# A change to a kernel

A Trainium2 kernel in raw Bass. Each change is traced through the code before it is run; then its result is given, and at the end why.

## The inputs

From the reference program:

~~~python
kernel_name = 'mk_macaron_d1_jaxref_r4_01ad4f'
~~~

The reference program's inputs, by name, type and shape:

~~~text
L0_attn_hidden_states: float32 [2, 2048, 256]
L0_attn_Wq: float32 [512, 256]
L0_attn_bq: float32 [512]
L0_attn_Wk: float32 [512, 256]
L0_attn_bk: float32 [512]
L0_attn_Wv: float32 [512, 256]
L0_attn_bv: float32 [512]
L0_attn_Wo: float32 [256, 512]
L0_attn_bo: float32 [256]
L0_ffn_w_gate: float32 [704, 256]
L0_ffn_w_up: float32 [704, 256]
L0_ffn_w_down: float32 [256, 704]
~~~

## The kernel

This version passes the check below. Parts that the changes do not touch are left out, as marked.

~~~python
from contextlib import ExitStack
import numpy as np
import concourse.bass as bass
from concourse import mybir
F32 = mybir.dt.float32
F32R = mybir.dt.float32r
ALU = mybir.AluOpType
ACT = mybir.ActivationFunctionType
AX_X = mybir.AxisListType.X
P = 128
BLOCK = 16
SIX = 6.0
# ... lines 13 to 18 left out
def macaron_kernel(nc, x_in, wq, bq, wk, bk, wv, bv, wo, bo, w_gate, w_up, w_down, out):
    T, D = x_in.shape
    I = w_gate.shape[0]
    E = wq.shape[0]
    B = 2
    S = T // B
    NT = T // P
    NS = S // P
    KD = D // P
# ... lines 28 to 30 left out
    Z = I + D
    ZB = Z // BLOCK
    HB = I // BLOCK
    HK = I // P
    HR = I - HK * P
    NG = S // 512
    ROOT = float(np.sqrt(D))
    SCALE = 1.0 / float(np.sqrt(D))
    LEAD = 4
# ... lines 40 to 43 left out
    with ctx:
        def sb(name, shape, dt=F32, at=ctx):
            return at.enter_context(nc.sbuf_tensor(name, shape, dt))
# ... lines 47 to 60 left out
        rk_row = sb("rk_row", [P, D])
# ... lines 62 to 65 left out
        nmean = sb("nmean", [P, NT])
        nmean_s = sb("nmean_s", [P, NT])
        var = sb("var", [P, NT])
        nmr = sb("nmr", [P, NT])
        st_junk = sb("st_junk", [P, 2, D])
        rstd = sb("rstd", [P, NT])
# ... lines 72 to 74 left out
        r_all = sb("r_all", [P, NT])
        ffn = ExitStack()
        z = sb("z", [P, Z], at=ffn)
        y = sb("y", [P, Z], at=ffn)
        yabs = sb("yabs", [P, Z], at=ffn)
        rounded = sb("rounded", [P, Z], at=ffn)
        grid = sb("grid", [P, Z], at=ffn)
        zq = sb("zq", [P, Z + HR], at=ffn)
        silu = sb("silu", [P, I], at=ffn)
        amax = sb("amax", [P, ZB], at=ffn)
# ... lines 85 to 94 stand in the diff
        wq_s = sb("wq_s", [P, KE, D], at=ffn)
# ... lines 96 to 101 stand in the diff
        bvB = sb("bvB", [P, KE, P], at=ffn)
        bo_row = sb("bo_row", [P, D], at=ffn)
        ffn.close()
        wy = (y[:, 0:I], z[:, 0:I])
        wabs = (yabs[:, 0:I], silu[:])
        wrnd = rounded[:, 0:I]
        wgrid = (grid[:, 0:I], zq[:, 0:I])
        att = ExitStack()
        k_hi = sb("k_hi", [P, KD, S], F32R, at=att)
        k_lo = sb("k_lo", [P, KD, S], F32R, at=att)
# ... lines 112 to 118 left out
        xn = sb("xn", [P, 4, D], at=att)
        junk = probs[:, 0:4 * D].rearrange("p (a d) -> p a d", d=D)
# ... lines 121 to 132 left out
        bank2 = ps("bank2", [P, 2, 512])
        bank_a = ps("bank_a", [P, 512])
# ... lines 135 to 144 left out
        aw = {k: sem("aw_" + k) for k in ("bcast", "woT", "woT_s", "prod", "m_f", "prod_s", "lo", "small",
                                          "small_s")}
        stat_set, mv_done, q_stats, q_rstd, q_nmr = (sem("stat_set"), sem("mv_done"), sem("q_stats"),
                                                     sem("q_rstd"), sem("q_nmr"))
        total_done, nmean_done, stats_done = sem("total_done"), sem("nmean_done"), sem("stats_done")
        var_eps, rstd_done, nmr_done = sem("var_eps"), sem("rstd_done"), sem("nmr_done")
        gu_done, silu_done, gu_read, xn_done = sem("gu_done"), sem("silu_done"), sem("gu_read"), sem("xn_done")
# ... lines 152 to 155 left out
        dn_done, down_done, delta_done, x_new = sem("dn_done"), sem("down_done"), sem("delta_done"), sem("x_new")
        rb_done, kn_done, r_done, kT_done, khi_done, klo_done = (sem("rb_done"), sem("kn_done"), sem("r_done"), sem("kT_done"),
                                                        sem("khi_done"), sem("klo_done"))
# ... lines 159 to 165 left out
        o_done, or_done, of_done, ri_done, x_att = (sem("o_done"), sem("or_done"), sem("of_done"),
                                                    sem("ri_done"), sem("x_att"))
        stored = sem("stored")
        block = ctx.enter_context(nc.Block())
        def blocks(ap):
# ... lines 171 to 178 stand in the diff
            with eng.Fori(LEAD, NT - 6, 2) as c:
                step(c, 0)
                step(c + 1, 1)
            for c in range(NT - 6, NT + 4):
                step(c, c % 2)
        def transposed(i, ch):
            return bank4[:, ch, :] if isinstance(i, int) and i == NS - 1 else bank2[:, ch % 2, :]
        def tile_rounds(eng, step):
            step(0)
            step(1)
            with eng.Fori(2, NS - 1) as i:
# ... lines 190 to 195 stand in the diff
            for j in range(0, GT, 4):
                tiles = range(j, min(j + 4, GT))
                cols = slice(j * P, (tiles[-1] + 1) * P)
                for kd in range(KD):
                    yield ([wraw[:, t * D + kd * P:t * D + (kd + 1) * P] for t in tiles],
                           w1_hi[:, kd, cols], w1_lo[:, kd, cols], -(-(tiles[-1] + 1) * D // I))
            for k in range(0, HK + 1, 2):
# ... lines 203 to 212 left out
        def _(sp):
# ... lines 214 to 220 left out
            sp.dma_start(wraw[0:HR, 5 * D:6 * D], w_gate[5 * P:I, :]).then_inc(w1_in, 16)
# ... lines 222 to 243 left out
        def _(pool):
# ... lines 245 to 250 left out
            def inverse_std(t, n):
                pool.wait_ge(stats_done, n + 1)
                nc.gpsimd.tensor_tensor(out=var[:, bass.ds(t, 1)], in0=var[:, bass.ds(t, 1)],
                                        in1=eps_all[:, bass.ds(t, 1)], op=ALU.add).then_inc(var_eps, 1)
                pool.wait_ge(var_eps, n + 1)
                nc.gpsimd.tensor_tensor(out=rstd[:, bass.ds(t, 1)], in0=var[:, bass.ds(t, 1)],
                                        in1=mhalf[:, bass.ds(t, 1)], op=ALU.pow).then_inc(rstd_done, 1)
                pool.wait_ge(rstd_done, n + 1)
                nc.gpsimd.tensor_tensor(out=nmr[:, bass.ds(t, 1)], in0=nmean[:, bass.ds(t, 1)],
                                        in1=rstd[:, bass.ds(t, 1)], op=ALU.mult).then_inc(nmr_done, 1)
            pool.wait_ge(half_set, 2)
            def quarter_std(n):
# ... lines 263 to 267 left out
                nc.gpsimd.tensor_tensor(out=nmr[:, q], in0=nmean[:, q], in1=rstd[:, q],
                                        op=ALU.mult).then_inc(q_nmr, 1)
            quarter_std(0)
            for i in range(NW):
# ... lines 272 to 276 left out
                if i >= 4:
                    for half in range(2):
                        last = nc.gpsimd.tensor_tensor(
                            out=blocks(wst[:, i - 4, half * HR:(half + 1) * HR]),
                            in0=blocks(wgrid[i % 2][:, HK * P:I]),
                            in1=spread(wsm[:, 2, i * HB + HK * P // BLOCK:(i + 1) * HB], HR // BLOCK), op=ALU.mult)
                last.then_inc(wc["q"], 1)
            def attention_weights(c):
                if c == NT - 4:
                    pool.wait_ge(b_in, 16 * 4)
# ... lines 287 to 293 stand in the diff
                    if f or between(c, 1 - LEAD, NT - 1):
                        pool.wait_ge(T_done, k - 1)
                    pieces = []
                    if between(c, -LEAD, NT - LEAD - 1):
                        pieces += [(I, Z, Z + HR - D)]
                    if between(c, 0, NT - 1):
                        pieces += [(0, I, 0), (I - HR, I, I)]
                    for lo, hi, to in pieces:
                        nb = (hi - lo) // BLOCK
                        last = nc.gpsimd.tensor_tensor(out=blocks(zq[:, to:to + hi - lo]), in0=blocks(grid[:, lo:hi]),
                                                       in1=spread(s_neg[:, par, lo // BLOCK:hi // BLOCK], nb),
                                                       op=ALU.mult)
                    last.then_inc(zq_done, 1)
                def step(c, par):
                    if between(c, 1 - LEAD, NT):
                        quantised(c - 1, 1 - par)
                    if between(c, 0, NT - LEAD - 1):
                        pool.wait_ge(inv_done, NCH * f + c + LEAD + 1)
                        nc.gpsimd.tensor_tensor(out=blocks(y[:, I:Z]), in0=blocks(z[:, I:Z]),
                                                in1=spread(s_inv[:, HB:ZB], D // BLOCK),
                                                op=ALU.mult).then_inc(yx_done, 1)
                    if f == 0 and isinstance(c, int) and -4 < c < 0:
                        quarter_std(c + 4)
                    if between(c, 3, NT + 2):
                        pool.wait_ge(down_done, NT * f + c - 2)
                        if f or between(c, 4, NT + 2):
                            pool.wait_ge(x_new, NT * f + c - 3)
                        nc.gpsimd.tensor_tensor(out=delta[:], in0=down[:, 1 - par, 0, :], in1=down[:, 1 - par, 1, :],
                                                op=ALU.add).then_inc(delta_done, 1)
                        pool.wait_ge(delta_done, NT * f + c - 2)
                        nc.gpsimd.tensor_tensor(out=x[:, c - 3, :], in0=x[:, c - 3, :], in1=delta[:],
                                                op=ALU.add).then_inc(x_new, 1)
                    if f == 0 and between(c, 4, NT + 3):
# ... lines 327 to 336 stand in the diff
                    nc.gpsimd.tensor_tensor(out=x[:, bass.ds(t, 4), :], in0=x[:, bass.ds(t, 4), :],
                                            in1=bias_row[:].unsqueeze(1).to_broadcast([P, 4, D]),
                                            op=ALU.add).then_inc(xb_done, 1)
                for g in range(NG):
                    pool.wait_ge(vhi_done, b * NG + (g + 1))
                    nc.gpsimd.tensor_tensor(out=v_hl[:, 4 * g:4 * g + 4, D:], in0=v_f[:],
                                            in1=v_hl[:, 4 * g:4 * g + 4, 0:D].bitcast(F32),
# ... lines 344 to 352 stand in the diff
                dve.wait_ge(x_in_s[n], 16)
                tiles = range(n * NT // 4, (n + 1) * NT // 4)
                q = slice(tiles[0], tiles[-1] + 1)
# ... lines 356 to 361 left out
                nc.vector.tensor_scalar(out=nmean[:, q], in0=mv[:, q, 0], scalar1=-1.0, scalar2=None,
                                        op0=ALU.mult).then_inc(q_stats, 1)
                nc.vector.tensor_scalar(out=var[:, q], in0=mv[:, q, 1], scalar1=EPS, scalar2=None,
                                        op0=ALU.add).then_inc(q_stats, 1)
            quarter_statistics(0)
            def weight_scales(n, first, last):
# ... lines 368 to 371 left out
                nc.vector.tensor_scalar(out=wsm[:, 1, c], in0=wsm[:, 0, c], scalar1=TINY * SIX, scalar2=INV_SIX_UP,
                                        op0=ALU.max, op1=ALU.mult).then_inc(wc["up"], 1)
                nc.vector.tensor_scalar(out=wsm[:, 2, c], in0=wsm[:, 0, c], scalar1=TINY * SIX, scalar2=-1.0 / SIX,
                                        op0=ALU.max, op1=ALU.mult).then_inc(wc["neg"], 1)
# ... lines 376 to 387 left out
            for i in range(NW):
# ... lines 389 to 397 left out
                nc.vector.scalar_tensor_tensor(out=wrnd, in0=wabs[i % 2], scalar=ROUND,
                                               in1=wy[i % 2], op0=ALU.max,
                                               op1=ALU.add).then_inc(wc["rnd"], 1)
# ... lines 401 to 403 left out
                nc.vector.scalar_tensor_tensor(out=wgrid[i % 2], in0=wabs[i % 2], scalar=ROUND,
                                               in1=wrnd, op0=ALU.max,
                                               op1=ALU.subtract).then_inc(wc["grid"], 1)
            dve.wait_ge(aw["prod_s"], 1)
            nc.vector.tensor_tensor(out=m_lo[:], in0=bank2[:, 0, :].rearrange("p (a d) -> p a d", d=D),
                                    in1=m_hi[:].bitcast(F32), op=ALU.subtract).then_inc(aw["lo"], 1)
            dve.wait_ge(aw["prod_s"], 2)
            nc.vector.tensor_tensor(out=nv[:, :, D:], in0=bank2[:, 1, :].rearrange("p (a d) -> p a d", d=D),
                                    in1=nv[:, :, 0:D].bitcast(F32), op=ALU.subtract).then_inc(aw["lo"], 1)
            def attention_weights(c):
                if c == NT + 2:
                    dve.wait_ge(aw["m_f"], 2)
                    nc.vector.tensor_tensor(out=bias_row[:], in0=bank4[:, 3, 0:D], in1=bo_row[:],
# ... lines 417 to 423 stand in the diff
                                            op=ALU.mult).then_inc(gu_read, 1)
                def step(c, par):
                    k = NCH * f + c + LEAD + 1
                    if between(c, -LEAD, NT - 1):
                        lo, hi = part(c)
                        n = slice(lo // BLOCK, hi // BLOCK)
                        if between(c, -LEAD, NT - LEAD - 1):
                            dve.wait_ge(xn_done, NT * f + c + LEAD + 1)
# ... lines 432 to 436 left out
                        nc.vector.tensor_scalar(out=s_up[:, n], in0=amax[:, n], scalar1=TINY * SIX,
                                                scalar2=INV_SIX_UP, op0=ALU.max, op1=ALU.mult).then_inc(up_done, 1)
                        if f or between(c, 2 - LEAD, NT - 1):
                            dve.wait_ge(zq_done, k - 2)
                        nc.vector.tensor_scalar(out=s_neg[:, par, n], in0=amax[:, n], scalar1=TINY * SIX,
                                                scalar2=-1.0 / SIX, op0=ALU.max, op1=ALU.mult).then_inc(neg_done, 1)
# ... lines 443 to 445 left out
                        if lo == I:
                            nc.vector.tensor_tensor(out=blocks(y[:, I:Z]), in0=blocks(z[:, I:Z]),
                                                    in1=spread(s_inv[:, HB:ZB], D // BLOCK),
                                                    op=ALU.mult).then_inc(yx_done, 1)
                        else:
                            nc.vector.tensor_tensor(out=blocks(y[:, 0:I]), in0=blocks(z[:, 0:I]),
                                                    in1=spread(s_inv[:, 0:HB], HB),
                                                    op=ALU.mult).then_inc(y_done, 1)
# ... lines 454 to 458 left out
                    if between(c, -LEAD, NT - 1):
                        if hi == Z:
                            dve.wait_ge(yx_done, NT * f + c + LEAD + 1)
                        dve.wait_ge(abs_done, k)
                        nc.vector.scalar_tensor_tensor(out=rounded[:, lo:hi], in0=yabs[:, lo:hi], scalar=ROUND,
                                                       in1=y[:, lo:hi], op0=ALU.max,
                                                       op1=ALU.add).then_inc(rnd_done, 1)
                        dve.wait_ge(rnd_done, k)
                        if f or between(c, 1 - LEAD, NT - 1):
                            dve.wait_ge(zq_done, k - 1)
                        nc.vector.scalar_tensor_tensor(out=grid[:, lo:hi], in0=yabs[:, lo:hi], scalar=ROUND,
                                                       in1=rounded[:, lo:hi], op0=ALU.max,
# ... lines 471 to 515 stand in the diff
                        q_lower(0)
                    dve.wait_ge(vr_done, k)
                    if g:
                        dve.wait_ge(vlo_done, k - 1)
# ... lines 520 to 529 stand in the diff
                dve.wait_ge(rb_done, b + 1)
                def maximum(i, ch):
                    dve.wait_ge(s_done, (b * NS + i) * 4 + (ch + 1))
                    nc.vector.reduce_max(m4[:, ch:ch + 1], bank4[:, ch, :], AX_X).then_inc(mc_done, 1)
                def shift_of(i):
# ... lines 535 to 538 left out
                    nc.vector.scalar_tensor_tensor(out=shift[:], in0=m1[:],
                                                   scalar=r_all[:, bass.ds(b * NS + i, 1)],
                                                   in1=r_all[:, bass.ds(b * NS + i, 1)], op0=ALU.add,
                                                   op1=ALU.subtract).then_inc(sh_done, 1)
                    dve.wait_ge(sh_done, n)
                    nc.vector.tensor_scalar(out=nbias[:], in0=shift[:], scalar1=-SCALE, scalar2=None,
                                            op0=ALU.mult).then_inc(nb_done, 1)
                def p_lower(i, ch):
                    dve.wait_ge(phi_done, (b * NS + i) * 4 + (ch + 1))
                    nc.vector.tensor_tensor(out=pT_lo[:, 4 * ch:4 * ch + 4, :],
                                            in0=transposed(i, ch).rearrange("p (a q) -> p a q", q=P),
                                            in1=pT_hi[:, 4 * ch:4 * ch + 4, :].bitcast(F32),
                                            op=ALU.subtract).then_inc(plo_done, 1)
                def take_sum(i):
                    if between(i, 1, NS - 1):
                        dve.wait_ge(x_att, b * NS + i)
                    dve.wait_ge(exp_done, b * NS + i + 1)
                    nc.vector.reciprocal(rinv[:], rsum[:]).then_inc(ri_done, 1)
                def finish(i):
                    n = b * NS + i + 1
                    dve.wait_ge(or_done, n)
                    nc.vector.tensor_tensor(out=o_f[:], in0=bank_a[:, 0:D], in1=o_r[:],
                                            op=ALU.add).then_inc(of_done, 1)
                    dve.wait_ge(of_done, n)
                    dve.wait_ge(ri_done, n)
                    if isinstance(i, int) and i == 0:
                        dve.wait_ge(xb_done, (b + 1) * NG)
                    nc.vector.scalar_tensor_tensor(out=x[:, b * NS + i, :], in0=o_f[:], scalar=rinv[:],
                                                   in1=x[:, b * NS + i, :], op0=ALU.mult,
                                                   op1=ALU.add).then_inc(x_att, 1)
                def tile_round(i):
# ... lines 570 to 573 left out
                            p_lower(i - 1, ch)
                    if between(i, 1, NS):
                        take_sum(i - 1)
                    if between(i, 0, NS - 1):
# ... lines 578 to 588 stand in the diff
            nc.scalar.activation(neg_ident[:], ident[:], ACT.Copy, scale=-1.0).then_inc(neg_set, 1)
            def move_group(n):
                _, hi_dst, lo_dst, _ = groups[n]
                act.wait_ge(wc["T"], n + 1)
                nc.scalar.activation(hi_dst, group_bank(n, hi_dst), ACT.Copy).then_inc(wc["hi"], 1)
                if 0 < n < G1:
                    lower_group(n - 1)
            def lower_group(n):
                _, hi_dst, lo_dst, _ = groups[n]
                act.wait_ge(wc["sub"], n + 1)
                nc.scalar.activation(lo_dst, group_bank(n, hi_dst), ACT.Copy).then_inc(wc["lo"], 1)
            moved = 0
            for i in range(NW):
# ... lines 602 to 604 left out
                nc.scalar.activation(wabs[i % 2], wy[i % 2], ACT.Abs, scale=ROUND).then_inc(wc["abs"], 1)
                if i == 1:
                    act.wait_ge(aw["prod"], 1)
                    nc.scalar.activation(m_hi[:], bank2[:, 0, :].rearrange("p (a d) -> p a d", d=D),
                                         ACT.Copy).then_inc(aw["prod_s"], 1)
                if i == 2:
                    for n, bank in enumerate((bank2[:, 1, :], bank_a[:])):
                        act.wait_ge(aw["woT"], n + 1)
                        nc.scalar.activation(woT[:, 2 * n:2 * n + 2, :].rearrange("p a d -> p (a d)"), bank,
                                             ACT.Copy).then_inc(aw["woT_s"], 1)
                if i == 4:
                    act.wait_ge(aw["prod"], 2)
                    nc.scalar.activation(nv[:, :, 0:D], bank2[:, 1, :].rearrange("p (a d) -> p a d", d=D),
                                         ACT.Copy).then_inc(aw["prod_s"], 1)
# ... lines 619 to 622 left out
            def down_upper():
                for n in range(G1, len(groups)):
                    move_group(n)
            def down_lower():
                for n in range(G1, len(groups)):
                    lower_group(n)
            def statistics(t, n):
                nc.scalar.activation(st_junk[:, 0, :], x[:, t, :], ACT.Identity,
                                     accum_out=total[:, bass.ds(t, 1)]).then_inc(total_done, 1)
                act.wait_ge(total_done, n + 1)
                nc.scalar.activation(nmean[:, bass.ds(t, 1)], total[:, bass.ds(t, 1)], ACT.Copy, scale=-1.0 / D)
                nc.scalar.activation(nmean_s[:, bass.ds(t, 1)], total[:, bass.ds(t, 1)], ACT.Copy,
                                     scale=-1.0 / D / ROOT).then_inc(nmean_done, 1)
                act.wait_ge(nmean_done, n + 1)
                nc.scalar.activation(st_junk[:, 1, :], x[:, t, :], ACT.Square, scale=1.0 / ROOT,
                                     bias=nmean_s[:, bass.ds(t, 1)], accum_out=var[:, bass.ds(t, 1)]).then_inc(stats_done, 1)
            def attention_weights(c):
# ... lines 640 to 653 stand in the diff
                        act.wait_ge(gu_read, NT * f + t)
                    nc.scalar.activation(silu[:], gu[:, 0:I], ACT.Silu).then_inc(silu_done, 1)
                def step(c, par):
                    k = NCH * f + c + LEAD + 1
                    bank = bank2[:].rearrange("p a (n t) -> p (a n) t", t=P)
                    if between(c, -LEAD, NT - 1):
# ... lines 660 to 662 left out
                        if hi == Z:
                            act.wait_ge(yx_done, NT * f + c + LEAD + 1)
                        nc.scalar.activation(yabs[:, lo:hi], y[:, lo:hi], ACT.Abs, scale=ROUND).then_inc(abs_done, 1)
                    if isinstance(c, int) and c == -2:
                        silu_gate(0)
                    if between(c, 1 - LEAD, NT):
                        t = slice(0, HK + 1 + KD) if between(c, 1, NT) else slice(HK, HK + KD)
                        act.wait_ge(T_done, k - 1)
                        nc.scalar.activation(T_hi[:, 1 - par, t, :], bank[:, t, :], ACT.Copy).then_inc(hi_done, 1)
                    if between(c, 2, NT + 1):
                        act.wait_ge(dn_done, NT * f + c - 1)
                        if f or between(c, 4, NT + 1):
                            act.wait_ge(x_new, NT * f + c - 3)
# ... lines 676 to 682 stand in the diff
                        last = nc.scalar.activation(T_lo[:, 1 - par, t, :], bank[:, t, :], ACT.Copy)
                        if between(c, 1, NT):
                            last = nc.scalar.activation(T_hi[HR:P, 1 - par, HK + KD, :], bank[HR:P, HK + KD, :], ACT.Copy)
                        last.then_inc(lo_done, 1)
                    if f == 0 and between(c, 3, NT + 2):
                        act.wait_ge(x_new, c - 2)
                        statistics(c - 3, c - 3)
                    if between(c, -1, NT - 3):
# ... lines 691 to 710 stand in the diff
                    if g == NG - 1:
                        act.wait_ge(qT_done, k - 1)
                        q_upper(0)
# ... lines 714 to 720 stand in the diff
                    for e, q_bank in enumerate((bank_a, bank_b)):
                        last = nc.scalar.activation(qT[:, e, cols], q_bank[:], ACT.Identity, bias=bqk[:, e:e + 1],
                                                    scale=1.0)
                    last.then_inc(qT_done, 1)
                def exponentials(i):
                    act.wait_ge(nb_done, b * NS + i + 1)
                    nc.scalar.activation(probs[:], bank4[:].rearrange("p a n -> p (a n)"), ACT.Exp,
                                         bias=nbias[:], scale=SCALE, accum_out=rsum[:]).then_inc(exp_done, 1)
                def p_upper(i, ch):
                    act.wait_ge(pT_done, (b * NS + i) * 4 + (ch + 1))
                    nc.scalar.activation(pT_hi[:, 4 * ch:4 * ch + 4, :].rearrange("p a q -> p (a q)"),
                                         transposed(i, ch), ACT.Copy).then_inc(phi_done, 1)
                def out_right(i):
                    act.wait_ge(o_done, b * NS + i + 1)
                    nc.scalar.activation(o_r[:], bank_a[:, D:], ACT.Copy).then_inc(or_done, 1)
                def tile_round(i):
                    if between(i, 1, NS):
                        for ch in range(4):
                            p_upper(i - 1, ch)
                    if between(i, 0, NS - 2):
                        act.wait_ge(s_done, (b * NS + i) * 4 + 4)
# ... lines 742 to 749 stand in the diff
                        new_statistics(NS - 1)
                def new_statistics(i):
# ... lines 752 to 759 stand in the diff
                return nc.tensor.transpose(dst, src, ident[:])
            def transpose_to(dst, src, first):
                return nc.tensor.matmul(dst, lhsT=src, rhs=ident[:], is_transpose=True, start=first, stop=True,
# ... lines 763 to 772 left out
            last.then_inc(aw["prod"], 1)
            pe.wait_ge(wo_in, 16)
            for n, bank in enumerate((bank2[:, 1, :], bank_a[:])):
# ... lines 776 to 779 left out
                last.then_inc(aw["woT"], 1)
            pe.wait_ge(aw["woT_s"], 2)
# ... lines 782 to 808 left out
            def down_transposes():
                for n in range(G1, len(groups)):
                    transpose_group(n)
            def down_less_upper():
                for n in range(G1, len(groups)):
                    weight_lower(n)
            def attention_weights(c):
                if c == NT - 2:
                    pe.wait_ge(aw["bcast"], 1)
                    product(bank_a[:, 0:D], bkB, wq_s).then_inc(aw["m_f"], 1)
                if c == NT:
# ... lines 820 to 824 left out
                    last.then_inc(aw["m_f"], 1)
# ... lines 826 to 834 left out
            def project_down(par):
                for k in range(HK + 1):
                    nc.tensor.matmul(dn[:], lhsT=T_hi[:, par, k if k < HK else HK + KD, :],
                                     rhs=wd_hl[:, k, :], start=k == 0, stop=False)
                for k in range(HK):
# ... lines 840 to 846 stand in the diff
                    if between(c, 1 - LEAD, NT):
                        pe.wait_ge(lo_done, k - 1)
                    if isinstance(c, int) and c == 1 - LEAD:
                        if f:
                            pe.wait_ge(gu_read, NT)
                        else:
                            pe.wait_ge(wc["lo"], G1)
                        gate_up(1 - par)
                    if between(c, -LEAD, NT - 1):
                        pe.wait_ge(zq_done, k)
                        cols = x_cols
                        if between(c, 0, NT - 1):
                            cols = [(n, n * P) for n in range(HK)] + x_cols + [(HK + KD, HK * P)]
                        for m, (n, col) in enumerate(cols):
                            last = transpose_to(bank2[:, n // 4, (n % 4) * P:(n % 4 + 1) * P],
                                                zq[:, col:col + P], m == 0 or n == 4)
                        last.then_inc(T_done, 1)
                    if between(c, 1, NT):
                        if f or between(c, 2, NT):
                            pe.wait_ge(down_done, NT * f + c - 1)
                        if f == 0 and isinstance(c, int) and c == 1:
                            pe.wait_ge(wc["lo"], len(groups))
                        project_down(1 - par)
                    if between(c, -LEAD, NT - 1):
                        pe.wait_ge(hi_done, k)
                        if between(c, 0, NT - 1):
                            for bank in range(2):
                                last = nc.tensor.matmul(bank2[:, bank, :], lhsT=neg_ident[:],
                                                        rhs=T_hi[:, par, 4 * bank:4 * bank + 4, :],
                                                        start=False, stop=True, skip_group_check=True)
                        else:
                            last = nc.tensor.matmul(bank2[:, 1, P:3 * P], lhsT=neg_ident[:],
                                                    rhs=T_hi[:, par, HK:HK + KD, :],
                                                    start=False, stop=True, skip_group_check=True)
                        last.then_inc(sub_done, 1)
                    if between(c, 2 - LEAD, NT - LEAD):
                        pe.wait_ge(gu_read, NT * f + c + 3)
# ... lines 884 to 901 stand in the diff
                    pe.wait_ge(klo_done, k)
                    if g:
                        pe.wait_ge(vf_done, k - 1)
                    for a in range(4):
                        t = slice(g * 512 + a * P, g * 512 + (a + 1) * P)
                        for kd in range(KD):
                            nc.tensor.matmul(bank4[:, a, :], lhsT=k_hi[:, kd, t], rhs=nv[:, kd, :],
                                             start=kd == 0, stop=False)
                            last = nc.tensor.matmul(bank4[:, a, D:], lhsT=k_lo[:, kd, t], rhs=nv[:, kd, 0:D],
# ... lines 911 to 917 stand in the diff
                        terms = [(m, kk, kd) for kd in range(KD)
                                 for m, kk in ((m_hi, k_hi), (m_hi, k_lo), (m_lo, k_hi))]
                        for n, (m, kk, kd) in enumerate(terms):
                            last = nc.tensor.matmul(q_bank[:], lhsT=m[:, kd, e * P:(e + 1) * P], rhs=kk[:, kd, cols],
                                                    start=n == 0, stop=n == len(terms) - 1)
                    last.then_inc(q_done, 1)
                def scores(i, ch):
                    cols = slice(ch * 512, (ch + 1) * 512)
# ... lines 926 to 938 left out
                def weighted_values(i):
                    if isinstance(i, int) and i == 0:
                        pe.wait_ge(vlo_done, (b + 1) * NG)
                    if between(i, 1, NS - 1):
                        pe.wait_ge(of_done, b * NS + i)
# ... lines 944 to 951 left out
                def tile_round(i):
# ... lines 953 to 955 left out
                        pe.wait_ge(exp_done, b * NS + i)
                    for ch in range(4):
                        if between(i, 0, NS - 1):
# ... lines 959 to 969 stand in the diff
    import concourse.bacc as _bacc
    from concourse.bass_utils import run_bass_kernel_spmd as _run
    nc = _bacc.Bacc("TRN2", target_bir_lowering=False, num_devices=1)
# ... lines 973 to 983 left out
~~~

## The check

Each version is built for the chip and then run in the instruction-level simulator with its race detector on. The run must end, and the outputs must be finite and agree with the reference within bounds. A version can fail by a data race, a semaphore race, a deadlock, NaN or inf, wrong values, a read of memory that it has not written, or a refusal by the build. The simulator fills memory that was never written with NaN and refuses most reads of bytes that still belong to an earlier tile. The race detector takes semaphore waits and drains, with what follows from them, as order. Queue order serves between TensorE's matmuls and transposes, except in the row-tile case below; on another engine it does not order a compute instruction's write after an earlier compute instruction's read, whatever the distance. It also counts as data races, when nothing orders them, two engines on one PSUM bank and 32-partition quadrant, reads included; two matmuls from different row tiles of one tiling mode into one bank and quadrant; and two Pool instructions in which different Q7 cores both read or both write the same 16 partitions, the cores being counted from each operand's start partition. A wait on an engine's compute instruction covers its earlier compute instructions. Most reads of SBUF or PSUM bytes last written under another tensor's name are refused, padding included.

## Change 1, to the kernel above

~~~diff
--- before.py
+++ after.py
@@ -85,10 +85,6 @@
         s_up = sb("s_up", [P, ZB], at=ffn)
         s_inv = sb("s_inv", [P, ZB], at=ffn)
         s_neg = sb("s_neg", [P, 2, ZB], at=ffn)
-        T_hi = sb("T_hi", [P, 2, HK + 1 + KD, P], F32R, at=ffn)
-        T_lo = sb("T_lo", [P, 2, HK + KD, P], F32R, at=ffn)
-        down = sb("down", [P, 2, 2, D], at=ffn)
-        delta = sb("delta", [P, D], at=ffn)
         wraw = sb("wraw", [P, NW * I], at=ffn)
         wst = sb("wst", [P, KD, P], at=ffn)
         wsm = sb("wsm", [P, 4, NW * HB], at=ffn)
@@ -96,6 +92,10 @@
         wk_s = sb("wk_s", [P, KE, D], at=ffn)
         wv_s = sb("wv_s", [P, KE, D], at=ffn)
         wo_s = sb("wo_s", [P, KD, E], at=ffn)
+        T_hi = sb("T_hi", [P, 2, HK + 1 + KD, P], F32R, at=ffn)
+        T_lo = sb("T_lo", [P, 2, HK + KD, P], F32R, at=ffn)
+        down = sb("down", [P, 2, 2, D], at=ffn)
+        delta = sb("delta", [P, D], at=ffn)
         woT = sb("woT", [P, KE, D], at=ffn)
         b3 = sb("b3", [P, 3, KE], at=ffn)
         bkB = sb("bkB", [P, KE, P], at=ffn)
@@ -171,8 +171,8 @@
             return ap.rearrange("p (b k) -> p b k", k=BLOCK)
         def spread(ap, n):
             return ap.unsqueeze(2).to_broadcast([P, n, BLOCK])
-        def ffn_rounds(eng, step, after=None):
-            for c in range(-LEAD, LEAD):
+        def ffn_rounds(eng, step, after=None, first=-LEAD):
+            for c in range(first, LEAD):
                 step(c, c % 2)
                 if after and c in after:
                     after[c]()
@@ -190,6 +190,8 @@
                 step(i)
             step(NS - 1)
             step(NS)
+        def at(c, value):
+            return isinstance(c, int) and c == value
         def part(c):
             return 0 if between(c, 0, NT - 1) else I, Z if between(c, -LEAD, NT - LEAD - 1) else I
         def weight_groups():
@@ -287,7 +289,7 @@
                     nc.gpsimd.tensor_copy(bkB[:], b3[:, 1, :].unsqueeze(2).to_broadcast([P, KE, P]))
                     nc.gpsimd.tensor_copy(bvB[:],
                                           b3[:, 2, :].unsqueeze(2).to_broadcast([P, KE, P])).then_inc(aw["bcast"], 1)
-            def ffn_round(f):
+            def ffn_step(f):
                 def quantised(c, par):
                     k = NCH * f + c + LEAD + 1
                     pool.wait_ge(grid_done, k)
@@ -327,10 +329,11 @@
                         inverse_std(c - 4, c - 4)
                     if f == 0 and isinstance(c, int):
                         attention_weights(c)
-                ffn_rounds(pool, step)
-            ffn_round(0)
+                return step
+            ffn_rounds(pool, ffn_step(0))
+            second_ffn = ffn_step(1)
             pool.wait_ge(aw["small"], 1)
-            with pool.Fori(0, B) as b:
+            for b in range(B):
                 def add_biases(g):
                     pool.wait_ge(kn_done, b * NG + (g + 1))
                     t = b * NS + 4 * g
@@ -344,9 +347,13 @@
                                             op=ALU.subtract).then_inc(vlo_done, 1)
                 for g in range(NG):
                     add_biases(g)
-                with pool.Fori(0, NS) as i:
+                with pool.Fori(0, NS - 1) as i:
                     inverse_std(b * NS + i, b * NS + i + NT)
-            ffn_round(1)
+                if b == B - 1:
+                    for c in (-4, -3):
+                        second_ffn(c, c % 2)
+                inverse_std((b + 1) * NS - 1, (b + 1) * NS - 1 + NT)
+            ffn_rounds(pool, second_ffn, first=-2)
         @block.vector
         def _(dve):
             def quarter_statistics(n):
@@ -417,7 +424,7 @@
                                             op=ALU.add).then_inc(aw["small"], 1)
                     nc.vector.tensor_copy(r0[:], bank4[:, 3, D:D + 1]).then_inc(aw["small"], 1)
                     nc.vector.tensor_copy(bqk[:], bank4[:, 3, D + 1:D + 3]).then_inc(aw["small"], 1)
-            def ffn_round(f):
+            def ffn_step(f):
                 def product(c):
                     dve.wait_ge(silu_done, NT * f + c + 1)
                     nc.vector.tensor_tensor(out=z[:, 0:I], in0=gu[:, I:G], in1=silu[:],
@@ -471,45 +478,48 @@
                                                        op1=ALU.subtract).then_inc(grid_done, 1)
                     if f == 0 and isinstance(c, int):
                         attention_weights(c)
-                ffn_rounds(dve, step)
-            ffn_round(0)
-            with dve.Fori(0, B) as b:
-                def normalise(g):
-                    k = b * NG + (g + 1)
-                    dve.wait_ge(nmr_done, b * NS + 4 * (g + 1))
-                    if g:
-                        dve.wait_ge(kT_done, k - 1)
-                        dve.wait_ge(r_done, b * NS + 4 * g)
-                    for a in range(4):
-                        t = b * NS + (4 * g + a)
-                        last = nc.vector.tensor_scalar(out=xn[:, a, :], in0=x[:, t, :],
-                                                       scalar1=nmean[:, bass.ds(t, 1)],
-                                                       scalar2=rstd[:, bass.ds(t, 1)], op0=ALU.add,
-                                                       op1=ALU.mult)
-                    last.then_inc(kn_done, 1)
-                def bias_products(g):
-                    if g == 0:
-                        dve.wait_ge(aw["small_s"], 1)
-                    dve.wait_ge(kn_done, b * NG + (g + 1))
-                    for a in range(4):
-                        t = b * NS + (4 * g + a)
-                        nc.vector.scalar_tensor_tensor(out=junk[:, a, :], in0=xn[:, a, :], scalar=1.0,
-                                                       in1=rk_row[:], op0=ALU.mult, op1=ALU.mult,
-                                                       accum_out=r_all[:, bass.ds(t, 1)]).then_inc(r_done, 1)
-                def keys_lower(g):
-                    dve.wait_ge(khi_done, b * NG + (g + 1))
-                    cols = slice(g * 512, (g + 1) * 512)
-                    nc.vector.tensor_tensor(out=k_lo[:, :, cols], in0=bank2[:], in1=k_hi[:, :, cols].bitcast(F32),
-                                            op=ALU.subtract).then_inc(klo_done, 1)
+                return step
+            ffn_rounds(dve, ffn_step(0))
+            second_ffn = ffn_step(1)
+            def normalise(b, g):
+                k = b * NG + (g + 1)
+                dve.wait_ge(nmr_done, b * NS + 4 * (g + 1))
+                if g:
+                    dve.wait_ge(kT_done, k - 1)
+                    dve.wait_ge(r_done, b * NS + 4 * g)
+                for a in range(4):
+                    t = b * NS + (4 * g + a)
+                    last = nc.vector.tensor_scalar(out=xn[:, a, :], in0=x[:, t, :],
+                                                   scalar1=nmean[:, bass.ds(t, 1)],
+                                                   scalar2=rstd[:, bass.ds(t, 1)], op0=ALU.add,
+                                                   op1=ALU.mult)
+                last.then_inc(kn_done, 1)
+            def bias_products(b, g):
+                if g == 0:
+                    dve.wait_ge(aw["small_s"], 1)
+                    dve.wait_ge(x_new, NT)
+                dve.wait_ge(kn_done, b * NG + (g + 1))
+                for a in range(4):
+                    t = b * NS + (4 * g + a)
+                    nc.vector.scalar_tensor_tensor(out=junk[:, a, :], in0=xn[:, a, :], scalar=1.0,
+                                                   in1=rk_row[:], op0=ALU.mult, op1=ALU.mult,
+                                                   accum_out=r_all[:, bass.ds(t, 1)]).then_inc(r_done, 1)
+            def keys_lower(b, g):
+                dve.wait_ge(khi_done, b * NG + (g + 1))
+                cols = slice(g * 512, (g + 1) * 512)
+                nc.vector.tensor_tensor(out=k_lo[:, :, cols], in0=bank2[:], in1=k_hi[:, :, cols].bitcast(F32),
+                                        op=ALU.subtract).then_inc(klo_done, 1)
+            for b in range(B):
                 def q_lower(i):
                     dve.wait_ge(qhi_done, b * NS + i + 1)
                     nc.vector.tensor_tensor(out=q_lo[:], in0=qT[:, :, bass.ds(i * P, P)], in1=q_hi[:].bitcast(F32),
                                             op=ALU.subtract).then_inc(qlo_done, 1)
-                normalise(0)
-                bias_products(0)
-                keys_lower(0)
-                normalise(1)
-                bias_products(1)
+                if b == 0:
+                    normalise(0, 0)
+                    bias_products(0, 0)
+                    keys_lower(0, 0)
+                    normalise(0, 1)
+                    bias_products(0, 1)
                 for g in range(NG):
                     k = b * NG + (g + 1)
                     if g == NG - 1:
@@ -520,10 +530,10 @@
                     nc.vector.tensor_tensor(out=v_f[:], in0=bank4[:, :, 0:D], in1=v_r,
                                             op=ALU.add).then_inc(vf_done, 1)
                     if g + 1 < NG:
-                        keys_lower(g + 1)
+                        keys_lower(b, g + 1)
                     if g + 2 < NG:
-                        normalise(g + 2)
-                        bias_products(g + 2)
+                        normalise(b, g + 2)
+                        bias_products(b, g + 2)
                 dve.wait_ge(r_done, (b + 1) * NS)
                 nc.vector.tensor_scalar(out=r_all[:, bass.ds(b * NS, NS)], in0=r_all[:, bass.ds(b * NS, NS)],
                                         scalar1=r0[:], scalar2=None, op0=ALU.add).then_inc(rb_done, 1)
@@ -578,11 +588,22 @@
                         shift_of(i)
                     if between(i, 0, NS - 2):
                         q_lower(i + 1)
+                    if at(i, NS - 1) and b + 1 < B:
+                        normalise(b + 1, 0)
+                    if at(i, NS) and b + 1 < B:
+                        keys_lower(b + 1, 0)
+                        bias_products(b + 1, 0)
+                        normalise(b + 1, 1)
+                    if at(i, NS) and b == B - 1:
+                        for c in (-4, -3):
+                            second_ffn(c, c % 2)
                     if between(i, 1, NS):
                         finish(i - 1)
+                    if at(i, NS) and b + 1 < B:
+                        bias_products(b + 1, 1)
                 dve.wait_ge(qT_done, (b + 1) * NG)
                 tile_rounds(dve, tile_round)
-            ffn_round(1)
+            ffn_rounds(dve, second_ffn, first=-2)
         @block.scalar
         def _(act):
             act.wait_ge(ident_done, 1)
@@ -640,14 +661,14 @@
                 if c == NT:
                     act.wait_ge(aw["m_f"], 1)
                     nc.scalar.activation(rk_row[:], bank_a[:, 0:D], ACT.Copy).then_inc(aw["small_s"], 1)
-            def ffn_round(f):
-                def normalise(t):
-                    if f:
-                        act.wait_ge(nmr_done, NT + t + 1)
-                    elif isinstance(t, int):
-                        act.wait_ge(q_nmr, 1 if t < NT // 4 else 4)
-                    nc.scalar.activation(z[:, I:Z], x[:, t, :], ACT.Identity, scale=rstd[:, bass.ds(t, 1)],
-                                         bias=nmr[:, bass.ds(t, 1)]).then_inc(xn_done, 1)
+            def normalise(f, t):
+                if f:
+                    act.wait_ge(nmr_done, NT + t + 1)
+                elif isinstance(t, int):
+                    act.wait_ge(q_nmr, 1 if t < NT // 4 else 4)
+                nc.scalar.activation(z[:, I:Z], x[:, t, :], ACT.Identity, scale=rstd[:, bass.ds(t, 1)],
+                                     bias=nmr[:, bass.ds(t, 1)]).then_inc(xn_done, 1)
+            def ffn_step(f):
                 def silu_gate(t):
                     act.wait_ge(gu_done, NT * f + t + 1)
                     if f or between(t, 1, NT - 1):
@@ -676,7 +697,7 @@
                         nc.scalar.activation(down[:, par, :, :].rearrange("p a d -> p (a d)"), dn[:], ACT.Copy,
                                              scale=0.5).then_inc(down_done, 1)
                     if between(c, -LEAD, NT - LEAD - 2):
-                        normalise(c + LEAD + 1)
+                        normalise(f, c + LEAD + 1)
                     if between(c, 1 - LEAD, NT):
                         t = slice(0, HK + KD) if between(c, 1, NT) else slice(HK, HK + KD)
                         act.wait_ge(sub_done, k - 1)
@@ -691,20 +712,22 @@
                         silu_gate(c + 2)
                     if f == 0 and isinstance(c, int):
                         attention_weights(c)
-                normalise(0)
-                ffn_rounds(act, step, None if f else {-2: down_upper, -1: down_lower})
-            ffn_round(0)
+                return step
+            normalise(0, 0)
+            ffn_rounds(act, ffn_step(0), {-2: down_upper, -1: down_lower})
+            second_ffn = ffn_step(1)
             act.wait_ge(aw["small"], 3)
             act.wait_ge(x_new, NT)
             act.wait_ge(dn_done, NT)
-            with act.Fori(0, B) as b:
-                def keys_upper(g):
-                    act.wait_ge(kT_done, b * NG + (g + 1))
-                    nc.scalar.activation(k_hi[:, :, g * 512:(g + 1) * 512], bank2[:],
-                                         ACT.Copy).then_inc(khi_done, 1)
+            def keys_upper(b, g):
+                act.wait_ge(kT_done, b * NG + (g + 1))
+                nc.scalar.activation(k_hi[:, :, g * 512:(g + 1) * 512], bank2[:],
+                                     ACT.Copy).then_inc(khi_done, 1)
+            for b in range(B):
                 def q_upper(i):
                     nc.scalar.activation(q_hi[:], qT[:, :, bass.ds(i * P, P)], ACT.Copy).then_inc(qhi_done, 1)
-                keys_upper(0)
+                if b == 0:
+                    keys_upper(0, 0)
                 for g in range(NG):
                     k = b * NG + (g + 1)
                     cols = slice(g * 512, (g + 1) * 512)
@@ -714,7 +737,7 @@
                     act.wait_ge(v_done, k)
                     nc.scalar.activation(v_r, bank4[:, :, D:], ACT.Copy).then_inc(vr_done, 1)
                     if g + 1 < NG:
-                        keys_upper(g + 1)
+                        keys_upper(b, g + 1)
                     act.wait_ge(vf_done, k)
                     nc.scalar.activation(v_hl[:, 4 * g:4 * g + 4, 0:D], v_f[:], ACT.Copy).then_inc(vhi_done, 1)
                     act.wait_ge(q_done, k)
@@ -742,8 +765,16 @@
                         q_upper(i + 1)
                     if between(i, 0, NS - 1):
                         exponentials(i)
+                    if at(i, NS - 1) and b == B - 1:
+                        normalise(1, 0)
+                    if at(i, NS) and b + 1 < B:
+                        keys_upper(b + 1, 0)
+                    if at(i, NS) and b == B - 1:
+                        second_ffn(-4, 0)
                     if between(i, 2, NS):
                         new_statistics(i - 2)
+                    if at(i, NS) and b == B - 1:
+                        second_ffn(-3, 1)
                     if between(i, 1, NS):
                         out_right(i - 1)
                     if isinstance(i, int) and i == NS:
@@ -752,8 +783,7 @@
                     act.wait_ge(x_att, b * NS + i + 1)
                     statistics(b * NS + i, b * NS + i + NT)
                 tile_rounds(act, tile_round)
-            act.wait_ge(x_att, NT)
-            ffn_round(1)
+            ffn_rounds(act, second_ffn, first=-2)
         @block.tensor
         def _(pe):
             def transpose(dst, src):
@@ -840,7 +870,7 @@
                     last = nc.tensor.matmul(dn[:, D:], lhsT=T_lo[:, par, k, :], rhs=wd_hl[:, k, 0:D],
                                             start=False, stop=k == HK - 1)
                 last.then_inc(dn_done, 1)
-            def ffn_round(f):
+            def ffn_step(f):
                 def step(c, par):
                     k = NCH * f + c + LEAD + 1
                     x_cols = [(HK + kd, Z + HR - D + kd * P) for kd in range(KD)]
@@ -884,18 +914,20 @@
                         gate_up(1 - par)
                     if f == 0 and isinstance(c, int):
                         attention_weights(c)
-                ffn_rounds(pe, step, None if f else {-3: down_transposes, -2: down_less_upper})
-            ffn_round(0)
-            with pe.Fori(0, B) as b:
-                def transpose_keys(g):
-                    pe.wait_ge(kn_done, b * NG + (g + 1))
-                    if g:
-                        pe.wait_ge(klo_done, b * NG + g)
-                    for kd in range(KD):
-                        for a in range(4):
-                            last = transpose(bank2[:, kd, a * P:(a + 1) * P], xn[:, a, kd * P:(kd + 1) * P])
-                    last.then_inc(kT_done, 1)
-                transpose_keys(0)
+                return step
+            ffn_rounds(pe, ffn_step(0), {-3: down_transposes, -2: down_less_upper})
+            second_ffn = ffn_step(1)
+            def transpose_keys(b, g):
+                pe.wait_ge(kn_done, b * NG + (g + 1))
+                if g:
+                    pe.wait_ge(klo_done, b * NG + g)
+                for kd in range(KD):
+                    for a in range(4):
+                        last = transpose(bank2[:, kd, a * P:(a + 1) * P], xn[:, a, kd * P:(kd + 1) * P])
+                last.then_inc(kT_done, 1)
+            for b in range(B):
+                if b == 0:
+                    transpose_keys(0, 0)
                 for g in range(NG):
                     k = b * NG + (g + 1)
                     cols = slice(g * 512, (g + 1) * 512)
@@ -911,7 +943,7 @@
                                                     start=False, stop=kd == KD - 1)
                     last.then_inc(v_done, 1)
                     if g + 1 < NG:
-                        transpose_keys(g + 1)
+                        transpose_keys(b, g + 1)
                     if g:
                         pe.wait_ge(qT_done, k - 1)
                     for e, q_bank in enumerate((bank_a, bank_b)):
@@ -959,11 +991,13 @@
                             scores(i, ch)
                         if between(i, 1, NS):
                             transpose_probs(i - 1, ch)
+                    if at(i, NS) and b + 1 < B:
+                        transpose_keys(b + 1, 0)
                     if between(i, 1, NS):
                         weighted_values(i - 1)
                 pe.wait_ge(vf_done, (b + 1) * NG)
                 tile_rounds(pe, tile_round)
-            ffn_round(1)
+            ffn_rounds(pe, second_ffn)
 _INS = ['L0_attn_hidden_states', 'L0_attn_Wq', 'L0_attn_bq', 'L0_attn_Wk', 'L0_attn_bk', 'L0_attn_Wv',
         'L0_attn_bv', 'L0_attn_Wo', 'L0_attn_bo', 'L0_ffn_w_gate', 'L0_ffn_w_up', 'L0_ffn_w_down']
 def kernel(**inputs):
~~~

### Trace

**1. The hunks in order.**
- Allocation: `T_hi`, `T_lo`, `down`, `delta` move behind `wo_s` within `ffn`.
- `ffn_rounds` gains `first`; `at(c, value)` is new.
- Pool: `ffn_step` returns `step`, b is unrolled, `second_ffn(-4)` and `(-3)` run before the last `inverse_std`.
- DVE: `normalise`, `bias_products`, `keys_lower` take b. `bias_products` waits on `x_new`. Next-batch calls go into rounds NS-1 and NS, before or after `finish`.
- ACT: `normalise(f, t)` and `keys_upper(b, g)` are hoisted. Next-batch keys, `normalise(1, 0)` and the two second FFN steps go into the last rounds, and the final wait on `x_att` goes.
- PE: `transpose_keys(b, g)` is called in round NS before `weighted_values`; batch 1 skips its own first call.

**2. Sizes.** `bank2` split as [KD, 512] gives KD = 2 and D = 256. Eight transpose slots give HK = 5, and `wst` halves of HR in 128 give HR = 64, so I = 704 and Z = 960. Four chunks of 512 score columns give S = 2048, so NG = 4, NS = 16, NT = 32.

**3. Do the early second FFN steps overwrite live attention data?** The buffers from `z` to `s_neg` take about 27 KB, while `k_hi` and `k_lo` together take 32768 bytes from the same base. So `z[:, I:Z]` lies in `k_hi`, and `zq` in `k_lo`. ACT issues `normalise(1, 0)` after `exponentials(15)`, which waits `nb_done` 32. That follows DVE's maxima of all four `s_done` chunks, so the score matmuls have finished reading the keys. DVE and Pool steps are behind the same event through `xn_done` and `grid_done`. These writes are ordered.

**4. Does ACT's `second_ffn(-3, 1)` close a cycle?** It waits `T_done` NCH+1, from PE's step -4. PE reaches that after `weighted_values(15)`, whose printed wait is `of_done` 31, from `finish(14)` in DVE round 15. PE's step -4 waits `zq_done` NCH+1, from Pool's `second_ffn(-3)`. Pool gets there after `stats_done` 63, from `new_statistics(14)`, which ACT issues before its step -3. DVE's step -3 needs `abs_done` NCH+2, and ACT makes that before its `T_done` wait. `out_right(15)` comes later, and nothing named here waits on it. There is no cycle on the printed lines. `T_hi` is written after `T_done`, hence after `weighted_values(15)` has read its operands. Where `o_r` and `o_f` are allocated is left out.

**5. Does `bias_products(0, 0)` collide with the moved FFN buffers?** `junk` is part of `probs`. The new `dve.wait_ge(x_new, NT)` comes after `down_done` 32 and so `dn_done` 32. That covers PE's reads of `T_hi`/`T_lo` and Pool's reads of `down` and `delta`. The attention-weight operands are covered by `small_s` and by DVE's own `m_f` wait of 2.

**6. Next-batch `xn` and `junk`, b = 0.** `normalise(1, 0)` in round 15 rewrites `xn`. PE's last reading is covered because `keys_lower(0, 3)` waited `khi_done` 4, behind `kT_done` 4. DVE's own reading is covered by `dve.wait_ge(r_done, (b + 1) * NS)`. `bias_products(1, 0)` in round 16 rewrites `probs` after the four `phi_done` waits of `p_lower(15, ch)`. Each of those follows a `pT_done`, so PE has finished reading `probs`. The later `exponentials` is behind `nb_done`. Both buffers hold.

**7. Next-batch keys in `bank2`, round 16.** `transpose_keys(1, 0)` waits `kn_done` 5. For g = 0 it has no other wait. DVE issued `normalise(1, 0)` in round 15 after `p_lower(14, ch)`, so `kn_done` 5 covers the DVE reads of `bank2` for tile 14, and through `phi_done` the ACT reads too. `transposed(15, ch)` is in `bank4`. The key transposes are safe.

**8. `bank4` in batch 1.** The v matmuls for g = 0 wait `klo_done` 5. `keys_lower(1, 0)` follows `p_lower(15, 3)` on DVE, so the reads of `bank4` are over.

**9. Is `bank_a` free when batch 1 starts its q product?** PE's last use in batch 0 is `weighted_values(15)`. Its readers are ACT's `out_right(15)`, `nc.scalar.activation(o_r[:], bank_a[:, D:], ...)`, and DVE's `finish(15)`, with `in0=bank_a[:, 0:D]`, incrementing `of_done` to 16.

PE then goes to b = 1, g = 0, with these printed waits:
- `pe.wait_ge(klo_done, k)` with k = 5;
- `if g: pe.wait_ge(vf_done, k - 1)`, skipped;
- `transpose_keys(b, g + 1)` for g+1 = 1: `kn_done` 6 and `klo_done` 5;
- `if g: pe.wait_ge(qT_done, k - 1)`, skipped.

It then runs `for e, q_bank in enumerate((bank_a, bank_b))` with `nc.tensor.matmul(q_bank[:], ...)`, start on n = 0, writing all of `bank_a`.

**10. Which of those waits reaches the readers?** DVE's round 16 in batch 0 is, in order: `p_lower(15, ch)`, `take_sum(15)`, `keys_lower(1, 0)` (`klo_done` 5), `bias_products(1, 0)`, `normalise(1, 1)` (`kn_done` 6), `finish(15)`, `bias_products(1, 1)`. Both increments come before `finish(15)`. A wait covers earlier instructions of its engine, not this later one. In the old order `finish(15)` came before batch 1's first `normalise`, so `kn_done` 5 covered it.

On ACT, `keys_upper(1, 0)` gives `khi_done` 5 before `new_statistics(14)` and `out_right(15)`. ACT's next increment, `vr_done` 5, is not needed by PE before this q product. The only `of_done` wait printed on PE is that in `weighted_values`, with value 15 in its last batch 0 trip.

**11. Could completion elsewhere imply it?** `normalise(1, 1)` waits `nmr_done` 24, already reached, `kT_done` 5 and `r_done` 20. None depends on `o_done` 16 being consumed. PE can therefore overwrite `bank_a` while `finish(15)` still awaits `or_done` 16. The region from the v matmuls through the q loop is printed whole, with no unseen wait in it. The Trainium skill's PSUM page says two engines on one bank and quadrant at once collide, even at disjoint columns. Here the very bytes are read and replaced.

**12. Same question at the end of batch 1.** PE's second FFN step -4 writes `bank2` behind `zq_done` NCH+1, whose chain passes DVE step -4 after `p_lower(15)`. That place is ordered. Later gate/up bank sharing rests partly on left-out allocations.

**13. Weighing.** No deadlock appears before batch 1. The fault to expect first is batch 1's g = 0 q matmul into `bank_a`, unordered with `finish(15)` and `out_right(15)` of batch 0. The missing order holds on every schedule, whereas wrong values would depend on timing. The forecast is a data race on PSUM.

Verdict before the run: it fails with a data race (chance of passing: 5 in 100).

### Result

The version failed with a data race.

~~~text
PsumBankConflict: PSUM bank conflict (core 0): PE WRITE(bank_a) and the earlier Activation READ(bank_a) both use PSUM bank 6, partitions 0-31, and nothing orders them: the earlier instruction is Activation instruction #587 and engine PE is only synchronized with Activation instructions through #582.
Prior Instruction I-2594 : ACT Activation wait:S[o_done]>=16 out=[dt.float32@o_r_set:[[256, 128], [1, 256]]] in=[dt.float32@bank_a_set+256:[[512, 128], [1, 256]], 0, 1, 0] func=ActivationFunctionType.Copy  update:S[or_done]++1
Current Instruction I-4278 :  PE Matmult out=[dt.float32@bank_a_set:[[512, 128], [1, 512]]] in=[dt.float32r@k_hi_set:[[4096, 128], [1, 512]], dt.float32r@m_hi_set:[[512, 128], [1, 128]]] start_tensor_calc=True stop_tensor_calc=False tile_size=(128, 128) tile_position=(0, 0) 
~~~

## Trying a fix

Steps 9 to 11 found this fault. Activation instruction #587 is `out_right(15)`, and the PE write is the g = 0 product of batch 1 with `start_tensor_calc=True`. PE is synchronized only through #582. A wait for `of_done` 16 also covers `or_done` 16.

~~~diff
--- before.py
+++ after.py
@@ -947,4 +947,6 @@
                     if g:
                         pe.wait_ge(qT_done, k - 1)
+                    elif b:
+                        pe.wait_ge(of_done, b * NS)
                     for e, q_bank in enumerate((bank_a, bank_b)):
                         terms = [(m, kk, kd) for kd in range(KD)
~~~

`finish(15)` raises `of_done` to 16 after reading `bank_a` and after `or_done` 16, so one wait orders both readers before the product. No cycle appears: `finish(15)` needs only `kT_done` 5 and `o_done` 16 from PE, both issued earlier. Later `of_done` increments follow this wait. The remaining risk is a second race hidden so far, most likely in the early second FFN steps, whose overlap with left-out attention buffers cannot be recounted. Chance of passing: 75 in 100.

The patched version passed the check.

The run confirms that the wait closes the reported conflict and shows no second fault or deadlock; it was not run on a chip. The patch cures the fault, giving up the overlap of batch 1's first q product with the end of batch 0. The forecast's "needs only `kT_done` 5 and `o_done` 16 from PE" is false: DVE's `p_lower(15)` also waits `phi_done`, which follows PE's `pT_done`. PE issues those transposes earlier, so no cycle follows.

## Why change 1 failed

The deciding rule is in the Trainium skill's PSUM page: engines must be kept apart by semaphore per bank and quadrant, reads included. Before the change `finish(15)` preceded batch 1's first `normalise` on DVE, so `kn_done` 5 covered both readers of `bank_a`. A chip would be harmed if the accesses met or the matmul came first: a collision error, or q data read in place of the attention output.

The trace in hindsight. The forecast was right. Steps 9 to 11 decided it by listing PE's waits and finding both `bank_a` readers behind the increments that meet them; step 10 names the very ACT read of the message.

One phrase in step 10 is false: "ACT's next increment, `vr_done` 5". After `khi_done` 5 come `total_done` 47 from `new_statistics(14)`, then others, and `or_done` 16, all before `vr_done` 5. PE's printed path to the q product waits on none of them, so the finding stands.

Steps 4 and 12 left allocations open. The pass of the patched version shows no fault there under the checker, and nothing about a chip.

To carry over. When a producer's next-batch work is hoisted ahead of the current batch's last readers, recheck each PSUM bank the other engine reuses: its old wait may now be met by an increment issued before those readers. Check the first trip especially, where `if g:` skips the steady-state wait.
